# A change to a kernel

A Trainium2 kernel in raw Bass. Each change is traced through the code before it is run; then its result is given, and at the end why.

## The inputs

The reference program's inputs, by name, type and shape:

~~~text
L0_attn_x: float32 [8, 256, 128]
L0_attn_Wq: float32 [128, 1024]
L0_attn_Wk: float32 [128, 1024]
L0_attn_Wv: float32 [128, 256]
L0_attn_Wo: float32 [256, 128]
L0_attn_Wg: float32 [128, 8]
L0_attn_bg: float32 [8]
L0_attn_Wog: float32 [128, 256]
L0_ffn_weight: float32 [128, 128]
L0_ffn_bias: float32 [128]
L1_attn_q_w: float32 [128, 128]
L1_attn_q_b: float32 [128]
L1_attn_k_w: float32 [128, 128]
L1_attn_k_b: float32 [128]
L1_attn_v_w: float32 [128, 128]
L1_attn_v_b: float32 [128]
L1_attn_o_w: float32 [128, 128]
L1_attn_o_b: float32 [128]
L1_ffn_router_w: float32 [128, 16]
L1_ffn_wg_r: float32 [16, 128, 32]
L1_ffn_wu_r: float32 [16, 128, 32]
L1_ffn_wd_r: float32 [16, 32, 128]
L1_ffn_wg_s: float32 [2, 128, 64]
L1_ffn_wu_s: float32 [2, 128, 64]
L1_ffn_wd_s: float32 [2, 64, 128]
~~~

## The kernel

This version passes the check below. Parts that the changes do not touch are left out, as marked.

~~~python
from contextlib import ExitStack
import concourse.bass as bass
from concourse import mybir
ALU = mybir.AluOpType
ACT = mybir.ActivationFunctionType
AX = mybir.AxisListType
F32 = mybir.dt.float32
BF16 = mybir.dt.bfloat16
U32 = mybir.dt.uint32
RMAX = bass.bass_isa.ReduceOp.max
P = 128
B, S, D = 8, 256, 128
C = S // P
H, DV = 8, 32
# ... lines 15 to 17 left out
NH, HD = 16, 8
QG = 4
NE, ME = 16, 32
# ... lines 21 to 26 stand in the diff
    import numpy as np
    beta, thr = np.float32(0.95), np.float32(1.0)
    def spikes(cur):
# ... lines 30 to 46 left out
def wait_apart(eng, semaphore, value, met):
    value = value if isinstance(value, int) else eng.to_reg(value)
    eng.wait_ge(*met)
    eng.wait_ge(semaphore, value)
class Chain:
    def __init__(self, eng, sem, index, per):
        self.eng, self.sem, self.index, self.per, self.k = eng, sem, index, per, 0
    def link(self, ins):
        self.k += 1
        ins.then_inc(self.sem, 1)
    def meet(self):
        self.eng.wait_ge(self.sem, self.index * self.per + self.k)
    def __call__(self, ins, met=None):
        self.link(ins)
        value = self.index * self.per + self.k
        if met is None:
            self.eng.wait_ge(self.sem, value)
        else:
            wait_apart(self.eng, self.sem, value, met)
    def end(self):
        assert self.k == self.per, f"{self.k} links, {self.per} counted on"
def fused_layers(nc, a, out):
    x_dram = a["x"].rearrange("b (c p) d -> b p c d", p=P)
    out_dram = out.rearrange("b (c p) d -> b p c d", p=P)
    with ExitStack() as ctx:
        def sb(name, shape, dt=F32):
            return ctx.enter_context(nc.sbuf_tensor(name, shape, dt))
# ... lines 74 to 84 left out
        vb_r, ob_r = rows[:, H + D:H + 2 * D], rows[:, H + 2 * D:H + 3 * D]
        ident, later, upto = cst[:, 0:P], cst[:, P:2 * P], cst[:, 2 * P:3 * P]
        gmask = cst[:, 3 * P:3 * P + 4]
        rev = cst[:, 3 * P + 4:3 * P + 4 + NE]
        head_of = cst[:, 3 * P + 4 + NE:3 * P + 4 + NE + H]
        esel = cst[0:3 * NE, 3 * P + 4 + NE + H:]
        identb = sb("identb", [P, P], BF16)
# ... lines 92 to 94 left out
        wfT = sb("wfT", [P, D], BF16)
        half = sb("half", [P, 2])
        xa = sb("xa", [P, B * C, D])
# ... lines 98 to 100 left out
        lp = sb("lp", [P, B * C, P], BF16)
# ... lines 102 to 105 left out
        wq_t = sb("wq_t", [P, 2, D])
        q8 = sb("q8", [P, B * C, D], BF16)
        xs = sb("xs", [P, 2, C, D]); xT = sb("xT", [P, 2, S])
# ... lines 109 to 114 left out
        rs = sb("rs", [P, C, D]); bn = sb("bn", [P, C, 6]); mv = sb("mv", [P, C, 2]); rstd = sb("rstd", [P, 2, C])
        qy = sb("qy", [P, C, D]); q8T = sb("q8T", [P, S], BF16)
        fb = sb("fb", [P, C, D], BF16)
        x2T = sb("x2T", [P, S]); cur = sb("cur", [P, 3, S])
        n1 = sb("n1", [P, 3, S], BF16); n2 = sb("n2", [P, 3, S], BF16)
        qn = sb("qn", [P, 2, S], BF16); kn = sb("kn", [P, S], BF16); km = sb("km", [P, 2, QG, S], BF16)
        va = sb("va", [P, 2, C, NH, 32])
        ee = sb("ee", [P, 2, 4, C, S])
        tq = sb("tq", [P, QG, C * 4, 32]); rd = sb("rd", [P, QG, C * 4]); on = sb("on", [P, C * 4, QG, HD])
        aT = sb("aT", [P, S])
        arA = sb("arA", [P, C, D]); abn = sb("abn", [P, C, 6]); amv = sb("amv", [P, C, 2]); ars = sb("ars", [P, 2, C])
# ... lines 126 to 132 stand in the diff
        yo = sb("yo", [P, 2, C, D])
        bank = [ctx.enter_context(nc.psum_tensor(f"bank{i}", [P, 512], F32)) for i in range(8)]
        two = [bank[0], bank[2]]
        wqk_in = sem("wqk_in"); w_in = sem("w_in"); w2_in = sem("w2_in"); c_in = sem("c_in"); cst_in = sem("cst_in")
        x0_in = [sem("x0_in_first"), sem("x0_in_second")]; x0T_ps = sem("x0T_ps"); x0T_sb = sem("x0T_sb"); z_ps = sem("z_ps"); z_sb = sem("z_sb")
        am_ps = sem("am_ps"); am_sb = sem("am_sb"); gate = sem("gate"); la_sb = sem("la_sb"); setup = sem("setup")
        half_sb = sem("half_sb")
# ... lines 140 to 148 left out
        q8_sb = sem("q8_sb"); q8T_ps = sem("q8T_ps"); q8T_sb = sem("q8T_sb"); f_ps = sem("f_ps"); f_rd = sem("f_rd")
        x2_sb = sem("x2_sb"); x2T_ps = sem("x2T_ps"); x2T_sb = sem("x2T_sb"); qk_ps = sem("qk_ps"); qk_sb = sem("qk_sb")
        vv_ps = sem("vv_ps"); vv_sb = sem("vv_sb"); qk_n = sem("qk_n"); km_sb = sem("km_sb"); va_sb = sem("va_sb"); xo_sb = sem("xo_sb")
        sc_ps = sem("sc_ps"); e_sb = sem("e_sb"); pv_ps = sem("pv_ps"); tr_sb = sem("tr_sb"); aT_sb = sem("aT_sb")
        w_ps = sem("w_ps"); w_rd = sem("w_rd"); x3_sb = sem("x3_sb"); x3T_ps = sem("x3T_ps"); x3T_sb = sem("x3T_sb")
        lg_ps = sem("lg_ps"); lg_rd = sem("lg_rd"); lge = sem("lge"); cmb_sb = sem("cmb_sb"); cT_ps = sem("cT_ps")
        cT_sb = sem("cT_sb"); cB_ps = sem("cB_ps"); cB_sb = sem("cB_sb"); up_ps = sem("up_ps"); th_sb = sem("th_sb")
        hb_sb = sem("hb_sb"); hc_sb = sem("hc_sb"); dn_ps = sem("dn_ps"); dn_rd = sem("dn_rd"); yo_sb = sem("yo_sb")
        out_done = sem("out_done"); yo_free = sem("yo_free")
        amv_sb = sem("amv_sb"); ars_sb = sem("ars_sb"); cmv_sb = sem("cmv_sb"); crs_sb = sem("crs_sb")
        dmv_sb = sem("dmv_sb"); drs_sb = sem("drs_sb")
        k_q = sem("k_q"); k_a = sem("k_a"); k_lif = sem("k_lif"); k_n = sem("k_n"); k_c = sem("k_c")
        k_top = sem("k_top"); k_up = sem("k_up"); k_d = sem("k_d")
        c3_sb = sem("c3_sb"); k_c3 = sem("k_c3"); k_pa = sem("k_pa"); k_pc = sem("k_pc"); k_pd = sem("k_pd"); k_fin = sem("k_fin")
        def xg(k):
            return gT[:, 0].rearrange("p h t -> p (h t)")[:, k * B * C * D // 2:(k + 1) * B * C * D // 2].rearrange("p (n d) -> p n d", d=D)
# ... lines 165 to 171 left out
        def steps(eng, body):
# ... lines 173 to 176 left out
                body(m * 2, 0)
                body(m * 2 + 1, 1)
            for i in range(B - 2, B + 2):
                body(i, i % 2)
# ... lines 181 to 187 stand in the diff
            return True, True, True, True
        @block.sync
        def _(sp):
            sp.dma_start(cst[:], a["cst"]).then_inc(cst_in, 16)
            for k in range(2):
                sp.dma_start(xg(k), x_dram[k * B // 2:(k + 1) * B // 2].rearrange("b p c d -> p (b c) d")).then_inc(x0_in[k], 16)
                if k == 0:
                    sp.dma_start(wvg[:], a["wvg"]).then_inc(c_in, 16)
            sp.dma_start(rows[:], a["rows"]).then_inc(c_in, 16)
            for dst, name in ((wqkvo, "wqkvo"), (cols, "cols"), (wr, "wr"), (wup, "wup"), (wdn, "wdn")):
                sp.dma_start(dst[:], a[name]).then_inc(w2_in, 16)
            def load(b, par, p1, p2):
                if p2:
                    sp.wait_ge(r1_sb, b - 1)
                sp.dma_start(xs[:, par], x_dram[bass.ds(b, 1)].rearrange("a p c d -> p (a c) d")).then_inc(x_in[par], 16)
            batches(sp, load)
            def store(b, par, p1, p2):
                sp.wait_ge(yo_sb, b + 1)
                sp.dma_start(out_dram[bass.ds(b, 1)].rearrange("a p c d -> p (a c) d"), yo[:, par]).then_inc(out_done, 16)
# ... lines 207 to 211 left out
        def _(pe):
# ... lines 213 to 228 left out
            pe.wait_ge(c_in, 32)
# ... lines 230 to 360 left out
            def score(i, par, g):
                if g == 0:
                    pe.wait_ge(km_sb, i + 1)
                for half_ in range(2):
                    n = i * 8 + 2 * g + half_ - 1
                    if not (isinstance(n, int) and n < 1):
                        pe.wait_ge(e_sb, n)
                    score_half(i, par, g, half_)
            def values(i, par, g):
                if g == 0:
                    pe.wait_ge(va_sb, i + 1)
                pe.wait_ge(e_sb, i * 8 + 2 * g + 2)
                if g == 2:
                    pe.wait_ge(tr_sb, i * 2 + 1)
                if g == 0 and not (isinstance(i, int) and i < 1):
                    pe.wait_ge(tr_sb, i * 2)
                for c in range(C):
                    for q in range(4):
                        ins = nc.tensor.matmul(bank[4][32 * q:32 * q + 32, (g % 2) * S:(g % 2 + 1) * S],
                                               va[:, par, c, 4 * q + g, :], ee[:, g % 2, q, c, :],
                                               start=(c == 0), stop=(c == C - 1), skip_group_check=True)
                ins.then_inc(pv_ps, 1)
            def step(i, par):
                ahead, core, behind, experts = parts(i)
                aa, cc, mm = i + 1, i - 1, i - 2
                def up(k):
                    bk = up_bank(i, k)
                    for n in range(2):
                        ins = nc.tensor.matmul(bank[bk][:, n * S:(n + 1) * S], wup[:, k, n, :], x3T[:, par, :], start=True, stop=True)
                    ins.then_inc(up_ps, 1)
                def spread(k):
                    for n in range(2):
                        ins = nc.tensor.matmul(bank[6][:, n * S:(n + 1) * S], eselb[:, (2 * k + n) * P:(2 * k + n + 1) * P],
                                               cT[:], start=True, stop=True)
                    ins.then_inc(cB_ps, 1)
                if core:
# ... lines 397 to 404 stand in the diff
                    else:
                        pe.wait_ge(q8_sb, 3)
                        pe.wait_ge(vv_sb, aa)
                    if behind and not (isinstance(i, int) and i < 2):
                        pe.wait_ge(lg_rd, cc)
                    bt = bank[5][:, 0:P].bitcast(BF16)
                    for c in range(C):
# ... lines 412 to 439 stand in the diff
                        pe.wait_ge(f_rd, aa + 1)
                    else:
                        pe.wait_ge(vv_sb, B)
                        pe.wait_ge(lg_rd, cc)
                    for c in range(C):
                        ins = nc.tensor.matmul(bank[5][:, c * P:(c + 1) * P], aT[:, c * P:(c + 1) * P], wqkvo[:, 3, :],
# ... lines 446 to 456 stand in the diff
                        pe.wait_ge(w_rd, cc + 1)
                    for c in range(C):
                        ins = nc.tensor.transpose(bank[5][:, c * P:(c + 1) * P], arA[:, c, :], ident)
                    ins.then_inc(x2T_ps, 1)
                if core:
                    score(i, par, 2)
                if ahead:
                    pe.wait_ge(x2T_sb, aa + 1)
                    for n in range(2):
                        ins = nc.tensor.matmul(bank[5][:, n * S:(n + 1) * S], wqkvo[:, n, :], x2T[:], start=True, stop=True)
                    ins.then_inc(qk_ps, 1)
# ... lines 468 to 484 stand in the diff
                    if ahead:
                        pe.wait_ge(vv_sb, aa + 1)
                    for c in range(C):
                        ins = nc.tensor.transpose(bank[5][:, c * P:(c + 1) * P], crA[:, 1 - par, c, :], ident)
# ... lines 489 to 495 stand in the diff
                    for c in range(C):
                        ins = nc.tensor.matmul(bank[5][:, c * NE:(c + 1) * NE], x3T[:, 1 - par, c * P:(c + 1) * P], wr[:],
# ... lines 498 to 504 stand in the diff
                                pe.wait_ge(hc_sb, mm * (NBLK - 1) + k)
                            src = hc if k else hb
                            ins = nc.tensor.matmul(bank[6][:, c * P:(c + 1) * P], src[:, k, c * P:(c + 1) * P], wdn[:, k, :],
                                                   start=(k == 0), stop=(k == NBLK - 1))
# ... lines 509 to 511 left out
        def _(act):
# ... lines 513 to 533 left out
            nc.scalar.activation(lz[:, 2], lz[:, 1], ACT.Exp, scale=-1.0).then_inc(act_one, 1)
# ... lines 535 to 541 left out
            def attn(b, par, p1, p2):
# ... lines 543 to 570 left out
                nc.scalar.activation(el[:], bank[7][:, 0:256].rearrange("p (g t) -> p g t", g=G2), ACT.Exp).then_inc(we_sb, 1)
# ... lines 572 to 577 left out
            def exps(i, par, g):
                n = i * 4 + g - 1
                if not (isinstance(n, int) and n < 1):
                    act.wait_ge(pv_ps, n)
                for h_ in range(2):
                    act.wait_ge(sc_ps, i * 8 + 2 * g + h_ + 1)
                    for q in (2 * h_, 2 * h_ + 1):
                        ins = nc.scalar.activation(ee[:, g % 2, q], bank[q][:, :].rearrange("p (c t) -> p c t", c=C),
                                                   ACT.Exp, scale=1.0 / (STEPS * STEPS * float(HD) ** 0.5))
                    ins.then_inc(e_sb, 1)
            def step(i, par):
                ahead, core, behind, experts = parts(i)
                aa, cc, mm = i + 1, i - 1, i - 2
                def tanh(k, bk):
                    act.wait_ge(up_ps, mm * NBLK + k + 1)
                    if k >= 2:
                        act.wait_ge(hb_sb, mm * NBLK + k - 1)
                    nc.scalar.activation(th[:, k % 2], bank[bk][:, 0:S], ACT.Tanh, scale=0.5).then_inc(th_sb, 1)
                def spread(k):
                    act.wait_ge(cB_ps, mm * 2 + k + 1)
                    nc.scalar.activation(cB[:, 2 * k:2 * k + 2], bank[6][:, :].rearrange("p (n t) -> p n t", n=2),
                                         ACT.Copy).then_inc(cB_sb, 1)
                if core:
                    exps(i, par, 0)
                if experts:
                    tanh(0, up_bank(i, 0))
                if ahead:
                    act.wait_ge(q8T_ps, aa + 1)
                    if not (isinstance(i, int) and i < 0):
# ... lines 607 to 621 stand in the diff
                        act.wait_ge(vv_ps, aa)
                    nc.scalar.activation(x2T[:], bank[5][:, 0:S], ACT.Copy).then_inc(x2T_sb, 1)
                if core:
                    exps(i, par, 2)
                if ahead:
                    act.wait_ge(qk_ps, aa + 1)
                    if not (isinstance(i, int) and i < 0):
                        act.wait_ge(qk_n, aa)
                    for n in range(2):
# ... lines 631 to 636 stand in the diff
                    act.wait_ge(x3T_ps, cc + 1)
                    nc.scalar.activation(x3T[:, 1 - par], bank[5][:, 0:S], ACT.Copy).then_inc(x3T_sb, 1)
                if core:
                    exps(i, par, 3)
                if ahead:
                    act.wait_ge(qk_n, aa + 1)
                    if not (isinstance(aa, int) and aa < 2):
                        act.wait_ge(pv_ps, aa * 4 - 4)
                    for g in range(QG):
# ... lines 646 to 653 stand in the diff
            nc.gpsimd.memset(half[:], -0.5).then_inc(half_sb, 1)
            nc.gpsimd.memset(va[:], 0.0).then_inc(half_sb, 1)
            gp.wait_ge(half_sb, 2)
            nc.gpsimd.memset(va[:, :, :, :, HD:HD + 1], float(STEPS)).then_inc(half_sb, 1)
            gp.wait_ge(half_sb, 3)
            def take_xT(b, par, p1, p2):
                if p2:
                    wait_apart(gp, s_ps, b * 2 - 2, (half_sb, 3))
                nc.gpsimd.tensor_copy(xT[:, par, :], xTa[:, bass.ds(b, 1), :].rearrange("p a t -> p (a t)")).then_inc(xT_sb, 1)
            gp.wait_ge(x0T_sb, 1)
            take_xT(0, 0, False, False)
            gp.wait_ge(wmax, 1)
            nc.gpsimd.partition_all_reduce(sw[:, 1:2], sw[:, 0:1], P, RMAX).then_inc(wmax_all, 1)
            gp.wait_ge(la_sb, 1)
            def rsqrt(var, tmp, dst, chain, done):
                chain(nc.gpsimd.tensor_scalar(tmp, var, EPS, None, ALU.add))
                nc.gpsimd.tensor_tensor(dst, tmp, half[:, 0:C], ALU.pow).then_inc(done, 1)
            def norm1(b):
                wait_apart(gp, mv_sb, b + 1, (half_sb, 3))
                ch = Chain(gp, c_pow, b, 1)
                rsqrt(mv[:, :, 1], rstd[:, 0], rstd[:, 1], ch, rstd_sb)
                ch.end()
            def attn(b, par, p1, p2):
                if p1:
                    take_xT(b, par, p1, p2)
                    gp.wait_ge(we_ps, b)
                nc.gpsimd.tensor_copy(laB[:].rearrange("p (h v) -> p h v", h=H),
                                      la[:, bass.ds(b * 2 + 1, 1), :].rearrange("p a h -> p (a h)").unsqueeze(2)
                                      .to_broadcast([P, H, DV])).then_inc(laB_sb, 1)
                if p1:
                    norm1(b - 1)
                gp.wait_ge(we_sb, b + 1)
                gp.wait_ge(v_sb, b + 1)
                if p1:
                    gp.wait_ge(st_ps, b)
                nc.gpsimd.tensor_tensor(vw[:].rearrange("p (h v) -> p h v", h=H),
                                        vs[:, par, 0, :].rearrange("p (h v) -> p h v", h=H),
                                        wv[:].unsqueeze(2).to_broadcast([P, H, DV]), ALU.mult).then_inc(vw_sb, 1)
            batches(gp, attn)
            norm1(B - 1)
            gp.wait_ge(xmax, 1)
            nc.gpsimd.partition_all_reduce(sx[:, 1:2], sx[:, 0:1], P, RMAX).then_inc(xmax_all, 1)
            def step(i, par):
                ahead, core, behind, experts = parts(i)
                aa, cc, mm = i + 1, i - 1, i - 2
                def weigh(k):
# ... lines 700 to 728 stand in the diff
                    ch(nc.gpsimd.tensor_scalar(drs[:, 0], dmv[:, :, 1], EPS, None, ALU.add))
                    ch(nc.gpsimd.tensor_tensor(drs[:, 1], drs[:, 0], half[:, 0:C], ALU.pow), met=(half_sb, 3))
                    ch.end()
                    wait_apart(gp, yo_free, mm + 1, (half_sb, 3))
                    for c in range(C):
                        ins = nc.gpsimd.tensor_scalar(yo[:, par, c:c + 1, :], drA[:, c:c + 1, :], dmv[:, c, 0:1], drs[:, 1, c:c + 1],
                                                      ALU.subtract, ALU.mult)
                    ins.then_inc(yo_sb, 1)
            steps(gp, step)
        @block.vector
        def _(dve):
            V = nc.vector
            def quantize(ch, src, scale, y, m, dst):
                ch(V.tensor_scalar(y, src, scale, FP8_MAX, ALU.mult, ALU.min))
                ch(V.tensor_scalar(m.bitcast(U32), y.bitcast(U32), 0x7F800000, None, ALU.bitwise_and))
                ch(V.tensor_scalar(m, m, 2.0 ** -6, 1.5 * 2.0 ** 20, ALU.max, ALU.mult))
                ch(V.scalar_tensor_tensor(y, y, -FP8_MAX, m, ALU.max, ALU.add))
                return V.tensor_tensor(dst, y, m, ALU.subtract)
            def scale_of(ch, s):
                ch(V.tensor_scalar(s[:, 0:1], s[:, 1:2], 1e-12, None, ALU.max))
                ch(V.reciprocal(s[:, 1:2], s[:, 0:1]))
                ch(V.tensor_scalar(s[:, 2:3], s[:, 1:2], FP8_MAX, FP8_MAX, ALU.mult, ALU.min))
                ch(V.reciprocal(s[:, 3:4], s[:, 2:3]))
            one = Chain(dve, dve_one, 0, 100)
            dve.wait_ge(cst_in, 16)
            V.tensor_copy(eselb[:], esel)
            V.tensor_scalar(shut[:], later, -1e30, None, ALU.mult)
            V.tensor_copy(oneh[:], head_of.unsqueeze(2).to_broadcast([P, H, P]))
            V.tensor_copy(identb[:], ident).then_inc(setup, 1)
            one(V.memset(lp[:], 0.0))
            dve.wait_ge(c_in, 32)
            dve.wait_ge(z_ps, 1)
            V.tensor_tensor(lz[:, 0], bank[7][:, 0:B * C * H].rearrange("p (n h) -> p n h", h=H),
                            bg_r.unsqueeze(1).to_broadcast([P, B * C, H]), ALU.add).then_inc(z_sb, 1)
            dve.wait_ge(w_in, 16 * 3)
            one(V.tensor_scalar(wo[:], wo[:], 0.5, None, ALU.mult))
            V.tensor_reduce(sw[:, 0:1], ffw[:], AX.X, ALU.max, apply_absolute_value=True).then_inc(wmax, 1)
            dve.wait_ge(gate, 1)
            V.scalar_tensor_tensor(la[:], lz[:, 3], -1.0, lz[:, 1], ALU.mult, ALU.subtract).then_inc(la_sb, 1)
# ... lines 768 to 773 left out
            V.tensor_copy(lp[:, :, 2 * H:3 * H], cum[:, 1]).then_inc(lp_sb, 1)
# ... lines 775 to 777 left out
            V.tensor_scalar(lnT[:, B:2 * B, :], bt, -1.0, None, ALU.mult).then_inc(lpT2_sb, 1)
# ... lines 779 to 783 left out
            V.tensor_scalar(wdn[:, 0, :], wdn[:, 0, :], 0.5, None, ALU.mult).then_inc(wf_sb, 1)
            def stats(ch, r, bnb, mvb, mv_done):
                for c in range(C):
                    ins = V.bn_stats(bnb[:, c, :], r[:, c, :])
                ch(ins, met=(c_in, 32))
                for c in range(C):
                    ins = V.bn_aggr(mvb[:, c, :], bnb[:, c, :])
                ins.then_inc(mv_done, 1)
# ... lines 792 to 796 left out
            def gate_out(b):
# ... lines 798 to 806 left out
                V.scalar_tensor_tensor(oT[:, :, P:S], ogt[:, :, P:S], 1.0, t1[:], ALU.add, ALU.mult).then_inc(oT_sb, 1)
# ... lines 808 to 816 left out
            def normal(b, ch):
                ch(scaled(rs, mv, rstd, rstd_sb, b, lambda c: xa[:, bass.ds(b * 2 + c, 1), :]))
                ch.link(V.tensor_reduce(amax[:, bass.ds(b, 1)], xa[:, bass.ds(b * 2, 2), :], AX.XY, ALU.max,
                                        apply_absolute_value=True))
                ch.end()
            def attn(b, par, p1, p2):
# ... lines 823 to 825 left out
                for c in range(C):
                    dve.wait_ge(s_ps, b * 2 + c + 1)
                    dve.wait_ge(d_sb, b * 2 + c + 1)
                    for k in range(2):
                        ins = V.tensor_tensor(pp[:, c, 4 * k:4 * k + 4, :], bank[k][:, :].rearrange("p (h t) -> p h t", h=4),
                                              dd[:, c, 4 * k:4 * k + 4, :], ALU.mult)
# ... lines 832 to 838 left out
            V.tensor_reduce(sx[:, 0:1], amax[:, 0:B], AX.X, ALU.max).then_inc(xmax, 1)
            dve.wait_ge(xmax_all, 1)
            scale_of(one, sx)
            one(V.tensor_tensor(scl[:], sx[:, 3:4], sw[:, 3:4], ALU.mult))
            dve.wait_ge(half_sb, 3)
            thr = lif_thresholds()
            def quant(n, b0, b1):
                y, m = (gT[:, k].rearrange("p h t -> p (h t)")[:, 0:(b1 - b0) * S].rearrange("p (c d) -> p c d", d=D)
                        for k in range(2))
# ... lines 848 to 863 stand in the diff
                scaled(qy, amv, ars, ars_sb, aa, lambda c: arA[:, c:c + 1, :]).then_inc(x2_sb, 1)
                ch.end()
            def take_v(aa):
                dve.wait_ge(vv_ps, aa + 1)
                V.tensor_tensor(cur[:, 2, :].rearrange("p (c d) -> p c d", c=C),
                                bank[5][:, 0:S].rearrange("p (c d) -> p c d", c=C),
                                vb_r.unsqueeze(1).to_broadcast([P, C, D]), ALU.add).then_inc(vv_sb, 1)
            def over(n, lo, hi):
                to, before = (n1, n2) if n % 2 == 0 else (n2, n1)
                if n == 0:
                    return V.tensor_scalar(to[:, lo:hi], cur[:, lo:hi], thr[0], None, ALU.is_gt)
                return V.scalar_tensor_tensor(to[:, lo:hi], cur[:, lo:hi], thr[n], before[:, lo:hi], ALU.is_gt, ALU.add)
            def spikes_qk(aa, par):
                if not (isinstance(aa, int) and aa < 2):
                    dve.wait_ge(sc_ps, aa * 8 - 8)
                if not (isinstance(aa, int) and aa < 1):
                    dve.wait_ge(km_sb, aa)
                V.scalar_tensor_tensor(qn[:, par], cur[:, 0], thr[3], n1[:, 0], ALU.is_gt, ALU.add)
                V.scalar_tensor_tensor(kn[:], cur[:, 1], thr[3], n1[:, 1], ALU.is_gt, ALU.add).then_inc(qk_n, 1)
            def spikes_v(aa, par):
                if not (isinstance(aa, int) and aa < 2):
                    dve.wait_ge(pv_ps, aa * 4 - 4)
                V.scalar_tensor_tensor(va[:, par, :, :, 0:HD], cur[:, 2].rearrange("p (c h d) -> p c h d", c=C, h=NH), thr[3],
                                       n1[:, 2].rearrange("p (c h d) -> p c h d", c=C, h=NH), ALU.is_gt, ALU.add)\
                    .then_inc(va_sb, 1)
            def turn(i, pair):
                dve.wait_ge(pv_ps, i * 4 + 2 * pair + 2)
# ... lines 891 to 904 stand in the diff
                V.tensor_tensor(cr[:], bank[5][:, 0:S].rearrange("p (c d) -> p c d", c=C), xa[:, bass.ds(cc * 2, 2), :], ALU.add)\
                    .then_inc(w_rd, 1)
                dve.wait_ge(w_rd, cc + 1)
                ch = Chain(dve, k_c, cc, 1)
                stats(ch, cr, cbn, cmv, cmv_sb)
# ... lines 910 to 947 stand in the diff
                    .then_inc(k_d, 1)
# ... lines 949 to 984 stand in the diff
                    quant(2, 2, B)
                if core:
                    turn(i, 0)
                if ahead:
                    dve.wait_ge(qk_sb, aa + 1)
                    lif = Chain(dve, k_lif, aa, 6)
                    lif.link(over(0, 0, 2))
                if experts:
                    gated(mm, 3, up_bank(i, 3))
                if ahead:
                    if experts:
                        take_v(aa)
                    lif.meet()
                    lif.link(over(1, 0, 2))
                if experts:
                    hidden(mm, 3, up_bank(i, 3))
# ... lines 1001 to 1029 stand in the diff
def kernel(**inputs):
    import numpy as np
    import concourse.bacc as bacc
    from concourse.bass_utils import run_bass_kernel_spmd
    w = {k: np.asarray(v) for k, v in inputs.items()}
    heads = lambda m: m.reshape(D, H, P).transpose(2, 1, 0)
    wide = lambda m: m.transpose(1, 0, 2).reshape(D, -1)
    blocks = lambda m: m.reshape(-1, P, D).transpose(1, 0, 2)
    gates = np.concatenate([wide(w["L1_ffn_wg_s"]), wide(w["L1_ffn_wg_r"])], 1).reshape(D, NBLK, 1, P)
    ups = np.concatenate([wide(w["L1_ffn_wu_s"]), wide(w["L1_ffn_wu_r"])], 1).reshape(D, NBLK, 1, P)
    p = np.arange(P)
    esel = np.zeros((P, NBLK - 1, EPB, ME), np.float32)
    for row in range(3 * NE):
        e = row % NE
        esel[row, e // EPB, e % EPB, :] = 1.0
    cst = np.concatenate([
        np.eye(P), p[:, None] > p[None, :], p[:, None] <= p[None, :],
        (p[:, None] // HD) % QG == np.arange(QG)[None, :],
        np.broadcast_to(np.arange(NE, 0, -1)[None, :], (P, NE)),
        (p[:, None] % H == np.arange(H)[None, :]) & (p[:, None] < 3 * H),
        esel.reshape(P, -1)], 1).astype(np.float32)
    arrays = {
        "x": w["L0_attn_x"],
        "cst": cst,
        "rows": np.broadcast_to(np.concatenate([w["L0_attn_bg"], w["L0_ffn_bias"], w["L1_attn_v_b"], w["L1_attn_o_b"]])[None, :],
                                (P, H + 3 * D)),
        "cols": np.stack([w["L1_attn_q_b"], w["L1_attn_k_b"]], 1),
        "wqT": heads(w["L0_attn_Wq"]), "wkT": heads(w["L0_attn_Wk"]),
# ... lines 1058 to 1073 left out
~~~

## The check

Each version is built for the chip and then run in the instruction-level simulator with its race detector on. The run must end, and the outputs must be finite and agree with the reference within bounds. A version can fail by a data race, a semaphore race, a deadlock, NaN or inf, wrong values, a read of memory that it has not written, or a refusal by the build. The simulator fills memory that was never written with NaN and refuses most reads of bytes that still belong to an earlier tile.

## Change 1, to the kernel above

~~~diff
--- before.py
+++ after.py
@@ -21,6 +21,7 @@
 NBLK = 5
 EPB = P // ME
 EPS = 1e-5
+FLT_MAX = 3.4028234663852886e38
 FP8_MAX = 448.0
 STEPS = 4
 def lif_thresholds():
@@ -126,7 +127,8 @@
         crA = sb("crA", [P, 2, C, D]); cbn = sb("cbn", [P, C, 6]); cmv = sb("cmv", [P, C, 2]); crs = sb("crs", [P, 2, C])
         drA = sb("drA", [P, C, D]); dbn = sb("dbn", [P, C, 6]); dmv = sb("dmv", [P, C, 2]); drs = sb("drs", [P, 2, C])
         x3T = sb("x3T", [P, 2, S]); cr = sb("cr", [P, C, D])
-        lg = sb("lg", [P, 8, C, NE]); ls = sb("ls", [P, 8, C]); comb = sb("comb", [P, C, NE])
+        lg = sb("lg", [P, 5, C, NE]); ls = sb("ls", [P, 4, C]); m8 = sb("m8", [P, C, 8]); two8 = sb("two8", [P, C, 8])
+        comb = sb("comb", [P, C, NE])
         comb3 = sb("comb3", [P, C, 3, NE], BF16); crest = sb("crest", [P, C, NE])
         cT = sb("cT", [3 * NE, S], BF16); cB = sb("cB", [P, NBLK - 1, S])
         th = sb("th", [P, 2, S]); ha = sb("ha", [P, 2, S]); hb = sb("hb", [P, NBLK, S]); hc = sb("hc", [P, NBLK, S])
@@ -181,7 +183,7 @@
         def loads(b, par):
             return b * 8 - 8 * par + 16
         def up_bank(i, k):
-            return (7, 0, 1, 2, 3)[k] if isinstance(i, int) and i >= B else (7, 7, 7, 6, 7)[k]
+            return (7, 0, 1, 2, 3)[k] if isinstance(i, int) and i >= B else (7, 6, 7, 7, 6)[k]
         def parts(i):
             if isinstance(i, int):
                 return tuple(0 <= n < B for n in (i + 1, i, i - 1, i - 2))
@@ -397,8 +399,6 @@
                     score(i, par, 0)
                 if experts:
                     up(0)
-                if behind:
-                    values(cc, 1 - par, 3)
                 if ahead:
                     if isinstance(i, int) and i <= 0:
                         pe.wait_ge(q8_sb, i + 2)
@@ -412,28 +412,34 @@
                         ins = nc.tensor.transpose(bt[:, c * P:(c + 1) * P],
                                                   q8[:, bass.ds(aa * 2 + c, 1), :].rearrange("p a d -> p (a d)"), identb[:])
                     ins.then_inc(q8T_ps, 1)
+                if behind:
+                    values(cc, 1 - par, 3)
                 if experts:
                     wait_apart(pe, dn_rd, mm + 1, (c_in, 32))
-                    pe.wait_ge(c3_sb, mm + 1)
-                    ct = bank[6][:, 0:P].bitcast(BF16)
-                    for c in range(C):
-                        ins = nc.tensor.transpose(ct[0:3 * NE, c * P:(c + 1) * P], comb3[:, c].rearrange("p k e -> p (k e)"), identb[:])
-                    ins.then_inc(cT_ps, 1)
+                    up(1)
                 if ahead:
                     pe.wait_ge(q8T_sb, aa + 1)
                     for c in range(C):
                         ins = nc.tensor.matmul(bank[5][:, c * P:(c + 1) * P], q8T[:, c * P:(c + 1) * P], wfT[:],
                                                start=True, stop=True)
                     ins.then_inc(f_ps, 1)
-                if experts:
-                    pe.wait_ge(cT_sb, mm + 1)
-                    spread(0)
-                    if up_bank(i, 1) == 7:
-                        pe.wait_ge(hb_sb, mm * NBLK + 1)
-                    up(1)
                 if core:
                     score(i, par, 1)
                     values(i, par, 0)
+                if experts:
+                    if up_bank(i, 2) == up_bank(i, 0):
+                        pe.wait_ge(hb_sb, mm * NBLK + 1)
+                    up(2)
+                    if not ahead:
+                        up(3)
+                        up(4)
+                    if up_bank(i, 1) == 6:
+                        pe.wait_ge(hb_sb, mm * NBLK + 2)
+                    wait_apart(pe, c3_sb, mm + 1, (c_in, 32))
+                    ct = bank[6][:, 0:P].bitcast(BF16)
+                    for c in range(C):
+                        ins = nc.tensor.transpose(ct[0:3 * NE, c * P:(c + 1) * P], comb3[:, c].rearrange("p k e -> p (k e)"), identb[:])
+                    ins.then_inc(cT_ps, 1)
                 if behind:
                     pe.wait_ge(aT_sb, cc + 1)
                     if ahead:
@@ -446,11 +452,8 @@
                                                start=True, stop=True)
                     ins.then_inc(w_ps, 1)
                 if experts:
-                    pe.wait_ge(cB_sb, mm * 2 + 1)
-                    spread(1)
-                    if up_bank(i, 2) == 7:
-                        pe.wait_ge(hb_sb, mm * NBLK + 2)
-                    up(2)
+                    pe.wait_ge(cT_sb, mm + 1)
+                    spread(0)
                 if ahead:
                     pe.wait_ge(x2_sb, aa + 1)
                     if behind:
@@ -468,17 +471,19 @@
                 if core:
                     values(i, par, 1)
                 if experts:
-                    pe.wait_ge(cB_sb, mm * 2 + 2)
-                    up(3)
+                    pe.wait_ge(cB_sb, mm * 2 + 1)
+                    spread(1)
+                    if ahead:
+                        pe.wait_ge(hb_sb, mm * NBLK + 3)
+                        up(3)
                 if ahead:
                     pe.wait_ge(qk_sb, aa + 1)
                     for c in range(C):
                         ins = nc.tensor.matmul(bank[5][:, c * P:(c + 1) * P], x2T[:, c * P:(c + 1) * P], wqkvo[:, 2, :],
                                                start=True, stop=True)
                     ins.then_inc(vv_ps, 1)
-                if experts:
-                    if up_bank(i, 4) == 7:
-                        pe.wait_ge(hb_sb, mm * NBLK + 3)
+                if experts and ahead:
+                    pe.wait_ge(cB_sb, mm * 2 + 2)
                     up(4)
                 if behind:
                     pe.wait_ge(x3_sb, cc + 1)
@@ -489,7 +494,6 @@
                     ins.then_inc(x3T_ps, 1)
                 if core:
                     score(i, par, 3)
-                if core:
                     values(i, par, 2)
                 if behind:
                     pe.wait_ge(x3T_sb, cc + 1)
@@ -498,7 +502,8 @@
                                                start=True, stop=True)
                     ins.then_inc(lg_ps, 1)
                 if experts:
-                    pe.wait_ge(hb_sb, mm * NBLK + 4)
+                    pe.wait_ge(hb_sb, mm * NBLK + 5)
+                    pe.wait_ge(cB_sb, mm * 2 + 2)
                     for c in range(C):
                         for k in range(NBLK):
                             if c == 0 and k:
@@ -607,15 +612,17 @@
                         act.wait_ge(f_ps, aa)
                     nc.scalar.activation(q8T[:], bank[5][:, 0:P].bitcast(BF16), ACT.Copy).then_inc(q8T_sb, 1)
                 if experts:
+                    tanh(1, up_bank(i, 1))
+                if core:
+                    exps(i, par, 1)
+                if experts:
+                    tanh(2, up_bank(i, 2))
+                    if not ahead:
+                        tanh(3, up_bank(i, 3))
+                        tanh(4, up_bank(i, 4))
                     act.wait_ge(cT_ps, mm + 1)
                     nc.scalar.activation(cT[:], bank[6][0:3 * NE, 0:P].bitcast(BF16), ACT.Copy).then_inc(cT_sb, 1)
                     spread(0)
-                    tanh(1, up_bank(i, 1))
-                if core:
-                    exps(i, par, 1)
-                if experts:
-                    spread(1)
-                    tanh(2, up_bank(i, 2))
                 if ahead:
                     act.wait_ge(x2T_ps, aa + 1)
                     if not (isinstance(i, int) and i < 0):
@@ -631,6 +638,8 @@
                         ins = nc.scalar.activation(cur[:, n, :], bank[5][:, n * S:(n + 1) * S], ACT.Identity, bias=cols[:, n:n + 1])
                     ins.then_inc(qk_sb, 1)
                 if experts:
+                    spread(1)
+                if experts and ahead:
                     tanh(3, up_bank(i, 3))
                     tanh(4, up_bank(i, 4))
                 if behind:
@@ -646,8 +655,8 @@
                         ins = nc.scalar.activation(km[:, 1 - par, g], kn[:], ACT.Copy, scale=gmask[:, g:g + 1])
                     ins.then_inc(km_sb, 1)
                 if behind:
-                    act.wait_ge(lg_rd, cc + 1)
-                    nc.scalar.activation(lg[:, 1], lg[:, 0], ACT.Exp).then_inc(lge, 1)
+                    act.wait_ge(k_top, cc * 6 + 2)
+                    nc.scalar.activation(lg[:, 2], lg[:, 1], ACT.Exp).then_inc(lge, 1)
             steps(act, step)
         @block.gpsimd
         def _(gp):
@@ -700,29 +709,29 @@
                     gp.wait_ge(hb_sb, mm * NBLK + k + 1)
                     gp.wait_ge(cB_sb, mm * 2 + (k - 1) // 2 + 1)
                     nc.gpsimd.tensor_tensor(hc[:, k], hb[:, k], cB[:, k - 1], ALU.mult).then_inc(hc_sb, 1)
-                if ahead:
-                    wait_apart(gp, amv_sb, aa + 1, (half_sb, 3))
-                    rsqrt(amv[:, :, 1], ars[:, 0], ars[:, 1], Chain(gp, k_pa, aa, 1), ars_sb)
-                if experts:
-                    weigh(1)
-                if ahead:
-                    wait_apart(gp, x2_sb, aa + 1, (half_sb, 3))
-                    nc.gpsimd.tensor_tensor(xa[:, bass.ds(aa * 2, 2), :], arA[:], ob_r.unsqueeze(1).to_broadcast([P, C, D]),
-                                            ALU.add).then_inc(xo_sb, 1)
-                if behind:
-                    wait_apart(gp, cmv_sb, cc + 1, (half_sb, 3))
-                    rsqrt(cmv[:, :, 1], crs[:, 0], crs[:, 1], Chain(gp, k_pc, cc, 1), crs_sb)
-                if experts:
-                    for k in range(2, NBLK):
-                        weigh(k)
-                if behind:
-                    wait_apart(gp, cmb_sb, cc + 1, (half_sb, 3))
-                    ch = Chain(gp, k_c3, cc, 3)
+                if experts:
+                    wait_apart(gp, cmb_sb, mm + 1, (half_sb, 3))
+                    ch = Chain(gp, k_c3, mm, 3)
                     ch(nc.gpsimd.tensor_copy(comb3[:, :, 0], comb[:]))
                     ch(nc.gpsimd.tensor_tensor(crest[:], comb[:], comb3[:, :, 0], ALU.subtract), met=(half_sb, 3))
                     ch(nc.gpsimd.tensor_copy(comb3[:, :, 1], crest[:]))
                     nc.gpsimd.tensor_tensor(comb3[:, :, 2], crest[:], comb3[:, :, 1], ALU.subtract).then_inc(c3_sb, 1)
                     ch.end()
+                if ahead:
+                    wait_apart(gp, amv_sb, aa + 1, (half_sb, 3))
+                    rsqrt(amv[:, :, 1], ars[:, 0], ars[:, 1], Chain(gp, k_pa, aa, 1), ars_sb)
+                if experts:
+                    weigh(1)
+                if ahead:
+                    wait_apart(gp, x2_sb, aa + 1, (half_sb, 3))
+                    nc.gpsimd.tensor_tensor(xa[:, bass.ds(aa * 2, 2), :], arA[:], ob_r.unsqueeze(1).to_broadcast([P, C, D]),
+                                            ALU.add).then_inc(xo_sb, 1)
+                if behind:
+                    wait_apart(gp, cmv_sb, cc + 1, (half_sb, 3))
+                    rsqrt(cmv[:, :, 1], crs[:, 0], crs[:, 1], Chain(gp, k_pc, cc, 1), crs_sb)
+                if experts:
+                    for k in range(2, NBLK):
+                        weigh(k)
                 if experts:
                     wait_apart(gp, dmv_sb, mm + 1, (half_sb, 3))
                     ch = Chain(gp, k_pd, mm, 2)
@@ -848,16 +857,11 @@
                 ch = Chain(dve, k_q, n, 4)
                 quantize(ch, xa[:, b0 * C:b1 * C, :], sx[:, 2:3], y, m, q8[:, b0 * C:b1 * C, :]).then_inc(q8_sb, 1)
                 ch.end()
-            def ffn_a(aa):
+            def take_ffn(aa):
                 dve.wait_ge(f_ps, aa + 1)
                 V.scalar_tensor_tensor(fb[:], bank[5][:, 0:S].rearrange("p (c d) -> p c d", c=C), scl[:, 0:1],
                                        fb_r.unsqueeze(1).to_broadcast([P, C, D]), ALU.mult, ALU.add).then_inc(f_rd, 1)
-                dve.wait_ge(f_rd, aa + 1)
-                ch = Chain(dve, k_a, aa, 2)
-                ch(V.tensor_tensor(qy[:], fb[:], xa[:, bass.ds(aa * 2, 2), :], ALU.add))
-                stats(ch, qy, abn, amv, amv_sb)
-                return ch
-            def ffn_b(aa, ch):
+            def ffn_end(aa, ch):
                 if not (isinstance(aa, int) and aa < 1):
                     dve.wait_ge(x2T_ps, aa)
                     dve.wait_ge(xo_sb, aa)
@@ -891,14 +895,6 @@
                 if not (isinstance(i, int) and i < 1):
                     dve.wait_ge(aT_sb, i)
                 V.transpose(tq[:, 2 * pair:2 * pair + 2].rearrange("p g b r -> p (g b r)"), bank[4][:, :]).then_inc(tr_sb, 1)
-            def attend(cc):
-                dve.wait_ge(tr_sb, cc * 2 + 2)
-                ch = Chain(dve, k_n, cc, 2)
-                ch(V.reciprocal(rd[:], tq[:, :, :, HD]))
-                ch(V.tensor_tensor(on[:].rearrange("p b g d -> p g b d"), tq[:, :, :, 0:HD],
-                                   rd[:].unsqueeze(3).to_broadcast([P, QG, C * 4, HD]), ALU.mult))
-                V.transpose(aT[:], on[:].rearrange("p b g d -> p (b g d)")).then_inc(aT_sb, 1)
-                ch.end()
             def project_a(cc):
                 dve.wait_ge(w_ps, cc + 1)
                 dve.wait_ge(xo_sb, cc + 1)
@@ -910,38 +906,35 @@
                 ch.end()
             def project_b(cc, par):
                 scaled(cr, cmv, crs, crs_sb, cc, lambda c: crA[:, par, c:c + 1, :]).then_inc(x3_sb, 1)
-            def logits(cc):
+            def per_token(t):
+                return t.unsqueeze(2).to_broadcast([P, C, NE])
+            def route_begin(cc):
                 dve.wait_ge(lg_ps, cc + 1)
-                ch = Chain(dve, k_top, cc, 12)
-                lp = bank[5][:, 0:C * NE].rearrange("p (c e) -> p c e", c=C)
-                ch(V.tensor_reduce(ls[:, 0], lp, AX.X, ALU.max))
-                V.tensor_tensor(lg[:, 0], lp, ls[:, 0].unsqueeze(2).to_broadcast([P, C, NE]), ALU.subtract).then_inc(lg_rd, 1)
-                dve.wait_ge(lg_rd, cc + 1)
-                return ch
-            def top2(cc, ch):
-                bc = lambda t: t.unsqueeze(2).to_broadcast([P, C, NE])
-                rv = rev.unsqueeze(1).to_broadcast([P, C, NE])
-                d, e, k1, s1, d2, k2, s2, es = (lg[:, n] for n in range(8))
-                ch(V.scalar_tensor_tensor(k1, d, 0.0, rv, ALU.is_equal, ALU.mult))
-                ch(V.tensor_reduce(ls[:, 1], k1, AX.X, ALU.max))
-                ch(V.tensor_tensor(s1, k1, bc(ls[:, 1]), ALU.is_equal))
-                ch(V.scalar_tensor_tensor(d2, s1, -1e30, d, ALU.mult, ALU.add))
-                ch(V.tensor_reduce(ls[:, 2], d2, AX.X, ALU.max))
-                ch(V.tensor_tensor(s2, d2, bc(ls[:, 2]), ALU.is_equal))
-                ch(V.tensor_tensor(k2, s2, rv, ALU.mult))
-                ch(V.tensor_reduce(ls[:, 3], k2, AX.X, ALU.max))
-                ch(V.tensor_tensor(s2, k2, bc(ls[:, 3]), ALU.is_equal))
-                ch(V.tensor_tensor(k1, s1, s2, ALU.add))
+                V.tensor_copy(lg[:, 0], bank[5][:, 0:C * NE].rearrange("p (c e) -> p c e", c=C)).then_inc(lg_rd, 1)
+            def route_largest(cc):
+                wait_apart(dve, lg_rd, cc + 1, (c_in, 32))
+                for c in range(C):
+                    ins = V.max(m8[:, c, :], lg[:, 0, c, :])
+                return ins
+            def route_less():
+                V.tensor_copy(two8[:, :, 0:2], m8[:, :, 0:2])
+                return V.tensor_tensor(lg[:, 1], lg[:, 0], per_token(m8[:, :, 0]), ALU.subtract)
+            def route_mark():
+                for c in range(C):
+                    ins = V.match_replace(lg[:, 4, c, :], two8[:, c, :], lg[:, 0, c, :], FLT_MAX)
+                return ins
+            def route_pick(cc):
                 dve.wait_ge(lge, cc + 1)
-                V.tensor_reduce(ls[:, 4], e, AX.X, ALU.add)
-                ch(V.tensor_tensor(es, e, k1, ALU.mult))
-                ch.end()
-                ch = Chain(dve, k_up, cc, 3)
-                ch(V.tensor_reduce(ls[:, 5], es, AX.X, ALU.add))
-                ch(V.scalar_tensor_tensor(ls[:, 6], ls[:, 4], 1e-9, ls[:, 5], ALU.mult, ALU.add))
-                ch(V.reciprocal(ls[:, 7], ls[:, 6]))
-                V.scalar_tensor_tensor(comb[:], es, 0.5, bc(ls[:, 7]), ALU.mult, ALU.mult).then_inc(cmb_sb, 1)
-                ch.end()
+                V.tensor_reduce(ls[:, 0], lg[:, 2], AX.X, ALU.add)
+                return V.scalar_tensor_tensor(lg[:, 3], lg[:, 4], FLT_MAX, lg[:, 2], ALU.is_ge, ALU.mult)
+            def route_sum():
+                return V.tensor_reduce(ls[:, 1], lg[:, 3], AX.X, ALU.add)
+            def route_norm():
+                return V.scalar_tensor_tensor(ls[:, 2], ls[:, 0], 1e-9, ls[:, 1], ALU.mult, ALU.add)
+            def route_inverse():
+                return V.reciprocal(ls[:, 3], ls[:, 2])
+            def route_weights():
+                V.scalar_tensor_tensor(comb[:], lg[:, 3], 0.5, per_token(ls[:, 3]), ALU.mult, ALU.mult).then_inc(cmb_sb, 1)
             def gated(cc, k, bk):
                 dve.wait_ge(th_sb, cc * NBLK + k + 1)
                 V.scalar_tensor_tensor(ha[:, k % 2], th[:, k % 2], 1.0, bank[bk][:, 0:S], ALU.add, ALU.mult)\
@@ -949,36 +942,69 @@
             def hidden(cc, k, bk):
                 dve.wait_ge(k_d, cc * NBLK + k + 1)
                 V.tensor_tensor(hb[:, k], ha[:, k % 2], bank[bk][:, S:2 * S], ALU.mult).then_inc(hb_sb, 1)
-            def finish_a(mm, par):
+            def expert_sum(mm, par):
                 dve.wait_ge(dn_ps, mm + 1)
                 if not (isinstance(mm, int) and mm < 1):
                     dve.wait_ge(yo_sb, mm)
                 V.tensor_tensor(drA[:], bank[6][:, 0:S].rearrange("p (c d) -> p c d", c=C), crA[:, par], ALU.add).then_inc(dn_rd, 1)
-                dve.wait_ge(dn_rd, mm + 2)
-                ch = Chain(dve, k_fin, mm, 1)
-                stats(ch, drA, dbn, dmv, dmv_sb)
-                ch.end()
+            def means(r, bnb):
+                for c in range(C):
+                    ins = V.bn_stats(bnb[:, c, :], r[:, c, :])
+                return ins
+            def variances(mvb, bnb, mv_done):
+                for c in range(C):
+                    ins = V.bn_aggr(mvb[:, c, :], bnb[:, c, :])
+                ins.then_inc(mv_done, 1)
             def step(i, par):
                 ahead, core, behind, experts = parts(i)
                 aa, cc, mm = i + 1, i - 1, i - 2
                 if experts:
+                    route = Chain(dve, k_up, mm, 1)
                     gated(mm, 0, up_bank(i, 0))
+                    dve.wait_ge(k_top, mm * 6 + 6)
+                    route.link(route_inverse())
                     hidden(mm, 0, up_bank(i, 0))
+                    route.meet()
+                    route_weights()
+                    route.end()
                 if behind:
                     turn(cc, 1)
-                    attend(cc)
-                if ahead:
-                    links = ffn_a(aa)
                 if experts:
                     gated(mm, 1, up_bank(i, 1))
+                if behind:
+                    heads = Chain(dve, k_n, cc, 2)
+                    dve.wait_ge(tr_sb, cc * 2 + 2)
+                    heads.link(V.reciprocal(rd[:], tq[:, :, :, HD]))
+                if experts:
                     hidden(mm, 1, up_bank(i, 1))
-                if ahead:
-                    ffn_b(aa, links)
+                if behind:
+                    heads.meet()
+                    heads.link(V.tensor_tensor(on[:].rearrange("p b g d -> p g b d"), tq[:, :, :, 0:HD],
+                                               rd[:].unsqueeze(3).to_broadcast([P, QG, C * 4, HD]), ALU.mult))
+                if ahead:
+                    take_ffn(aa)
+                if behind:
+                    heads.meet()
+                    V.transpose(aT[:], on[:].rearrange("p b g d -> p (b g d)")).then_inc(aT_sb, 1)
+                    heads.end()
+                if ahead:
+                    links = Chain(dve, k_a, aa, 2)
+                    dve.wait_ge(f_rd, aa + 1)
+                    links.link(V.tensor_tensor(qy[:], fb[:], xa[:, bass.ds(aa * 2, 2), :], ALU.add))
+                if experts:
+                    gated(mm, 2, up_bank(i, 2))
+                if ahead:
+                    links.meet()
+                    links.link(means(qy, abn))
+                if experts:
+                    hidden(mm, 2, up_bank(i, 2))
+                if ahead:
+                    wait_apart(dve, k_a, aa * 2 + 2, (c_in, 32))
+                    variances(amv, abn, amv_sb)
                 if behind:
                     project_a(cc)
-                if experts:
-                    gated(mm, 2, up_bank(i, 2))
-                    hidden(mm, 2, up_bank(i, 2))
+                if ahead:
+                    ffn_end(aa, links)
                 if behind:
                     project_b(cc, 1 - par)
                 if isinstance(i, int) and i == 0:
@@ -1001,29 +1027,62 @@
                 if ahead:
                     lif.meet()
                     lif.link(over(2, 0, 2))
+                if experts:
+                    gated(mm, 4, up_bank(i, 4))
+                if ahead:
                     lif.meet()
                     spikes_qk(aa, 1 - par)
                     if not experts:
                         take_v(aa)
                 if experts:
-                    gated(mm, 4, up_bank(i, 4))
+                    hidden(mm, 4, up_bank(i, 4))
                 if ahead:
                     dve.wait_ge(vv_sb, aa + 1)
                     lif.link(over(0, 2, 3))
-                if experts:
-                    hidden(mm, 4, up_bank(i, 4))
+                if behind:
+                    route = Chain(dve, k_top, cc, 6)
+                    route_begin(cc)
                 if ahead:
                     lif.meet()
-                    lif(over(1, 2, 3))
-                    lif(over(2, 2, 3))
+                    lif.link(over(1, 2, 3))
+                if behind:
+                    route.link(route_largest(cc))
+                if ahead:
+                    lif.meet()
+                    lif.link(over(2, 2, 3))
+                if behind:
+                    route.meet()
+                    route.link(route_less())
+                if ahead:
+                    lif.meet()
                     spikes_v(aa, 1 - par)
                     lif.end()
                 if behind:
-                    top2(cc, logits(cc))
-                if experts:
-                    finish_a(mm, par)
+                    wait_apart(dve, k_top, cc * 6 + 2, (c_in, 32))
+                    route.link(route_mark())
+                if experts:
+                    expert_sum(mm, par)
+                    final = Chain(dve, k_fin, mm, 1)
+                if behind:
+                    route.meet()
+                    route.link(route_pick(cc))
+                if experts:
+                    dve.wait_ge(dn_rd, mm + 2)
+                    final.link(means(drA, dbn))
+                if behind:
+                    route.meet()
+                    route.link(route_sum())
+                if experts:
+                    wait_apart(dve, k_fin, mm + 1, (c_in, 32))
+                    variances(dmv, dbn, dmv_sb)
+                    final.end()
+                if behind:
+                    route.meet()
+                    route.link(route_norm())
+                    route.end()
                 if isinstance(i, int) and i < 0:
                     quant(1, 1, 2)
+            V.memset(two8[:], -FLT_MAX)
             dve.sem_inc(dn_rd, 1)
             quant(0, 0, 1)
             steps(dve, step)
~~~

### Trace

1. The diff, hunk by hunk.
- `FLT_MAX` is added.
- SBUF: `lg` goes from 8 to 5 planes and `ls` from 8 to 4; `m8` and `two8` (`[P, C, 8]`) are new.
- `up_bank` for i < B goes from (7, 7, 7, 6, 7) to (7, 6, 7, 7, 6); the tail stays (7, 0, 1, 2, 3).
- PE: `values(cc, 1 - par, 3)` moves after the q8 transposes. `up(1)` now precedes `cT`. `up(2)`, and with `not ahead` also `up(3)` and `up(4)`, stand before the `cT` transposes. The spreads move later. Banks 6, 7, 0–3; semaphores `hb_sb`, `c3_sb`, `cT_sb`, `cB_sb`, `dn_rd`.
- ACT: tanh and spread are reordered to match; the router's Exp reads `lg[:, 1]` after `k_top`.
- GpSimd: the `comb3` split moves from the end of step cc to the start of step mm.
- DVE: the router is rebuilt on `V.max` and `match_replace` and split over two steps. Chains `k_top` 6, `k_up` 1, `k_n` 2, `k_a` 2 and `k_fin` 1 are interleaved.
- A memset of `two8` precedes the steps.

2. Chain counts. `k_top` links `route_largest`, `route_less`, `route_mark`, `route_pick`, `route_sum`, `route_norm`: 6. `k_up` links `route_inverse`: 1. `k_n` links the reciprocal and the product: 2. `k_a` links the add and `means`: 2, and `ffn_end` still calls `ch.end()`. `k_fin`: 1. `k_lif`: three `over(.., 0, 2)` and three `over(.., 2, 3)`: 6. Every `end()` assertion holds.

3. Router data. Who writes `two8` columns 2 to 7? `V.memset(two8[:], -FLT_MAX)`, before `quant(0, 0, 1)`, whose chain waits on later DVE completions, well before the first `match_replace`. Columns 0 and 1 come from `route_less`, and `wait_apart(dve, k_top, cc * 6 + 2, ...)` stands before `route_mark`. The Exp on ACT waits on the same value, `k_top` at `cc * 6 + 2`, so `lg[:, 1]` is written. `lge` guards `lg[:, 2]`. Marked entries become FLT_MAX, and `is_ge` turns them into 1, so two experts are kept even on a tie. For cc = 0: `k_top` reaches 6 in step 1, and step 2 (mm = 0) waits for `mm * 6 + 6` = 6. This closes.

4. `comb` and `comb3` reuse. Can `route_weights` of mm overwrite `comb` while GpSimd still reads mm - 1? DVE passed `dn_ps` in `expert_sum(mm - 1)`; the down matmuls wait on `hc_sb`, whose products GpSimd issues after its waited `k_c3` links. The final subtraction reads `crest` and `comb3`, not `comb`. The transposes of `comb3` for mm - 1 precede the spreads that `weigh` waits on through `cB_sb`. Closed.

5. A middle step, i = 4, mm = 2, all four parts true.
- `up(0)` to bank 7 follows the previous step's `hb_sb` total of 5 blocks.
- `up(1)` to bank 6 follows `dn_rd` at 3: one seed plus two sums.
- `up(2)` to bank 7 waits `hb_sb` 11, which is `hidden(2, 0)`.
- `cT` to bank 6 waits `hb_sb` 12, which frees `up(1)`.
- `spread(0)` waits `cT_sb`; `spread(1)` waits `cB_sb` 5.
- `up(3)` to bank 7 waits `hb_sb` 13, which frees `up(2)`.
- `up(4)` to bank 6 waits `cB_sb` 6.
- The down matmuls wait `hb_sb` 15 and `cB_sb` 6.
Every reuse of banks 6 and 7 has its reader waited for.

6. Can that middle step deadlock? PE reaches `up(2)` after `values(i, par, 0)`, which needs `turn(cc, 1)`; that follows only `hidden(mm, 0)` and `values(cc, 1 - par, 3)`, both available. `c3_sb` needs `cmb_sb`, issued after `hidden(mm, 0)`. ACT's `tanh(2)` follows `exps(i, par, 1)`, whose scores PE has issued. `ffn_end` needs `ars_sb`, which GpSimd gives after `comb3` alone. `route_begin` needs `lg_ps`, which PE issues after `x3T_sb`. `lge` waits only on `k_top` and prior ACT work. No cycle is found.

7. The tail. `parts(i)` for an int is `tuple(0 <= n < B for n in (i + 1, i, i - 1, i - 2))`. At i = 8 and 9 (B = 8), `up_bank` gives 7, 0, 1, 2, 3: distinct banks, so `up(3)` and `up(4)` without waits suit them. At i = 8, `values(7, ..., 3)` waits `e_sb` 64 before bank 0 is written, so the last scores have been read.

8. Is `not ahead` the same condition as `i >= B`? `steps` ends with `for i in range(B - 2, B + 2)`, so i = 7 is run with an int. Then i + 1 = 8 fails `n < B`: ahead is False, while core, behind and experts are True, with mm = 5. `up_bank(7, k)` tests `i >= B`, 7 >= 8, False, so the banks are 7, 6, 7, 7, 6. The two conditions differ at i = 7.

9. PE at i = 7, by hand. `pe.wait_ge(hb_sb, mm * NBLK + 1)` waits 26, then `up(2)` writes bank 7. `if not ahead:` then issues `up(3)`, also to bank 7, and `up(4)` to bank 6, with no wait between. The wait `hb_sb, mm * NBLK + 3` (28) stands only in `if ahead:`.

The readers of `up(2)` are ACT's `tanh(2, 7)`, released by `up_ps` 28, then DVE's `gated(5, 2, 7)` and `hidden(5, 2, 7)`. Nothing makes `up(3)` wait for any of them. `tanh(2)` reads `bank[7][:, 0:S]` while `up(3)` may write the same columns.

10. Could another wait order it indirectly? Between the increment of `up(2)` and the matmuls of `up(3)`, PE executes no wait at all. PE's last wait, `hb_sb` 26, concerns block 0. So no order exists on any schedule. The Trainium skill's PSUM page states that the hardware does not arbitrate between a TensorE write and a ScalarE or VectorE access to one bank and quadrant; it is a collision error with wrong data.

11. The same place in bank 6: `up(4)` is issued before `hb_sb` reaches 27, so it also lacks an order against `tanh(1)`, `gated(5, 1, 6)` and `hidden(5, 1, 6)`. The following `if up_bank(i, 1) == 6` wait comes after it, and then the `cT` transposes and `spread(0)` overwrite bank 6 without waiting for `up(4)`'s readers (`hb_sb` 30). ACT does not hang: `tanh(3)` and `tanh(4)` wait `hb_sb` 27 and 28, which DVE can still give. The step would run on with overwritten data rather than stop.

12. Weighing. Steps 2 to 7 close for i up to 6 and for i = 8 and 9. Step 9 is certain: at i = 7 PE writes bank 7 with nothing ordering it after ACT's and DVE's reads of `up(2)`, and bank 6 suffers the same way. Wrong values would follow, but with the race detector on, the unordered access is met first. No build refusal is visible in the printed lines; the new `max` and `match_replace` operands lie in SBUF as fp32. The forecast is a data race on PSUM at step B - 1.

Verdict before the run: it fails with a data race (chance of passing: 3 in 100).

### Result

The version failed with a data race.

~~~text
PsumBankConflict: PSUM bank conflict (core 0): PE WRITE(bank6) and the earlier Activation READ(bank6) both use PSUM bank 6, partitions 0-31, and nothing orders them: the earlier instruction is Activation instruction #355 and engine PE is only synchronized with Activation instructions through #354.
Prior Instruction I-2425 : ACT Activation wait:S[up_ps]>=27 out=[dt.float32@th_set+256:[[512, 128], [1, 256]]] in=[dt.float32@bank6_set:[[512, 128], [1, 256]], 0, 0.5, 0] func=ActivationFunctionType.Tanh  update:S[th_sb]++1
Current Instruction I-1627 :  PE Matmult out=[dt.float32@bank6_set:[[512, 128], [1, 256]]] in=[dt.float32@x3T_set+256:[[512, 128], [1, 256]], dt.float32@wup_set+1024:[[1280, 128], [1, 128]]] start_tensor_calc=True stop_tensor_calc=True tile_size=(128, 128) tile_position=(0, 0) 
~~~

## Trying a fix

Step 11 found it: bank 6, `wup_set+1024` is `up(4)`, and `up_ps` 27 marks `tanh(1)` at mm = 5, i = 7. Per step 8, `not ahead` outruns `up_bank`. Scores occupy banks 0–3 there, so a repair must test `core`, on PE and ACT alike.

~~~diff
--- before.py
+++ after.py
@@ -431,5 +431,5 @@
                         pe.wait_ge(hb_sb, mm * NBLK + 1)
                     up(2)
-                    if not ahead:
+                    if not core:
                         up(3)
                         up(4)
@@ -474,5 +474,5 @@
                     pe.wait_ge(cB_sb, mm * 2 + 1)
                     spread(1)
-                    if ahead:
+                    if core:
                         pe.wait_ge(hb_sb, mm * NBLK + 3)
                         up(3)
@@ -483,5 +483,5 @@
                                                start=True, stop=True)
                     ins.then_inc(vv_ps, 1)
-                if experts and ahead:
+                if experts and core:
                     pe.wait_ge(cB_sb, mm * 2 + 2)
                     up(4)
@@ -618,5 +618,5 @@
                 if experts:
                     tanh(2, up_bank(i, 2))
-                    if not ahead:
+                    if not core:
                         tanh(3, up_bank(i, 3))
                         tanh(4, up_bank(i, 4))
@@ -640,5 +640,5 @@
                 if experts:
                     spread(1)
-                if experts and ahead:
+                if experts and core:
                     tanh(3, up_bank(i, 3))
                     tanh(4, up_bank(i, 4))
~~~

At i = 7 `core` holds, so `up(3)` waits for `hb_sb` 28 and `up(4)` for `cB_sb` 12, as in a middle step; ACT places `tanh(3)` and `tanh(4)` after `spread(1)` to match. Steps 8 and 9 keep the early order on distinct banks. No count changes and no cyclic wait appears. The risk is a fault in steps 7 to 9 that the first one hid. Chance of passing: 88 in 100.

The patched version passed the check.

The patched version passed, so the run confirms the wait order at i = 7 and shows no fault in steps 8 and 9; it was not run on a chip. The patch cures the fault and gives up only an early `up(3)` and `up(4)`, with their `tanh` calls, at i = 7. "so a repair must test `core`" is too strong: a test of `i >= B` on an int agrees with `up_bank` as well. The five replaced conditions were tested only together.

## Why change 1 failed

The rule is in the message and in the Trainium skill's PSUM page: TensorE writing while ScalarE reads the same bank and quadrant is an error with wrong data. Before the change, `if up_bank(i, 4) == 7` and its like tied each wait to the bank, and `up(3)` in bank 6 followed a `cB_sb` wait. A chip could give wrong values too: even without an exact overlap, block 1 could be overwritten before its readers finish.

The trace in hindsight. The forecast of a data race was right. Step 8 decided it, by separating `not ahead` from `i >= B` at i = 7. The reported pair is step 11's bank 6, while steps 9 and 12 put bank 7 first; both overlaps exist in the printed code. The patched version has neither.

Step 6 is wrong in two details. "that follows only `hidden(mm, 0)`" is false: `route_inverse`, `route_weights` and a `k_top` wait also precede `turn(cc, 1)`. "after `comb3` alone" is false: `wait_apart(gp, amv_sb, aa + 1, ...)` also stands before `ars_sb`. Neither makes a cycle.

Step 11 is loose about `spread(0)`: its `cT_sb` wait does order it after `tanh(4)`, which ACT issues before the `cT` copy. Only `up(4)`'s DVE readers stay unordered against `spread(0)`; the `cT` transposes wait for none of `up(4)`'s readers, as the step says.

The pass of the patched version settles, in the simulator only, the doubts over the router and middle-step deadlock.

To carry over. When a change issues PSUM writes early under one condition and picks their banks under another, evaluate both at each peeled boundary step. Where they differ, check that each bank reuse is ordered, directly or through a chain of waits, after the previous readers.
